# A change to a kernel

A Trainium2 kernel in raw Bass. Each change is traced through the code before it is run; then its result is given, and at the end why.

## The inputs

From the reference program:

~~~python
kernel_name = 'mk_prb_d1_jaxref_r4_80b870'
_drawn_inputs = setup_inputs
def setup_inputs(seed: int=0):
    np.random.seed(seed)
    _w = jnp.asarray
    def _L0_attn_setup():
        import jax, jax.numpy as jnp
        import numpy as np
        HEADS = 32
        key = jax.random.key(seed)
        ks = jax.random.split(key, 5)
        H = 1024
        B, S = (2, 512)
        w_scale = 1.0 / np.sqrt(H)
        return {'x': jax.random.normal(ks[0], (B, S, H), dtype=jnp.float32), 'attn_qkvw': jax.random.normal(ks[1], (H, 3 * H), dtype=jnp.float32) * w_scale, 'attn_qkvb': jax.random.normal(ks[2], (3 * H,), dtype=jnp.float32) * 0.02, 'attn_ow': jax.random.normal(ks[3], (H, H), dtype=jnp.float32) * w_scale, 'attn_ob': jax.random.normal(ks[4], (H,), dtype=jnp.float32) * 0.02}
    _L0_attn_in = _L0_attn_setup()
    def _L0_ffn_setup():
        import jax, jax.numpy as jnp
        import numpy as np
        IN_F = 1024
        OUT_F = 1024
        RANK = 8
        NUM_EXPERTS = 64
        TOP_K = 16
        ROUTER_DIM = 16
        ALPHA = 32
        SCALING = ALPHA / TOP_K
        BOTTLENECK = NUM_EXPERTS * RANK
        key = jax.random.key(seed)
        ks = jax.random.split(key, 5)
        x = jax.random.normal(ks[0], (4, 1024, IN_F), dtype=jnp.float32)
        bound_a = float(np.sqrt(6.0 / IN_F))
        A_w = jax.random.uniform(ks[1], (BOTTLENECK, IN_F), jnp.float32, -bound_a, bound_a)
        B_w = jax.random.normal(ks[2], (OUT_F, BOTTLENECK), dtype=jnp.float32) * 0.02
        Wq_w = jax.random.normal(ks[3], (ROUTER_DIM, IN_F), dtype=jnp.float32) * 0.02
        keys = jax.random.normal(ks[4], (NUM_EXPERTS, ROUTER_DIM), dtype=jnp.float32) * 0.01
        return {'x': x, 'A_w': A_w, 'B_w': B_w, 'Wq_w': Wq_w, 'keys': keys}
    _L0_ffn_in = _L0_ffn_setup()
    _d = {'L0_attn_x': _L0_attn_in['x'], 'L0_attn_attn_qkvw': _L0_attn_in['attn_qkvw'], 'L0_attn_attn_qkvb': _L0_attn_in['attn_qkvb'], 'L0_attn_attn_ow': _L0_attn_in['attn_ow'], 'L0_attn_attn_ob': _L0_attn_in['attn_ob'], 'L0_ffn_A_w': _L0_ffn_in['A_w'], 'L0_ffn_B_w': _L0_ffn_in['B_w'], 'L0_ffn_Wq_w': _L0_ffn_in['Wq_w'], 'L0_ffn_keys': _L0_ffn_in['keys']}
    _x0 = _d['L0_attn_x']
    _d['L0_attn_x'] = jax.random.normal(jax.random.fold_in(jax.random.key(seed), 1), (1, 2048, 1024), dtype=_x0.dtype)
    del _x0
    return _d
def setup_inputs(seed=0):
    import zlib
    import numpy as np
    out = dict(_drawn_inputs(seed))
    spreads = {}
    factors = {'L0_attn_attn_qkvb': 2.833, 'L0_attn_attn_ob': 2.885}
    for name, (base, spread) in spreads.items():
        noise = np.random.default_rng([zlib.crc32(name.encode()), seed]).standard_normal(out[name].shape)
        drawn = base * np.exp(spread * noise) if base else spread * noise
        out[name] = jnp.asarray(drawn.astype(out[name].dtype))
    for name, factor in factors.items():
        out[name] = (out[name] * factor).astype(out[name].dtype)
    return out
~~~

## The kernel

This version passes the check below. Parts that the changes do not touch are left out, as marked.

~~~python
from contextlib import ExitStack
import concourse.bass as bass
from concourse import mybir
F32 = mybir.dt.float32
F32R = mybir.dt.float32r
ALU = mybir.AluOpType
ACT = mybir.ActivationFunctionType
AX_X = mybir.AxisListType.X
P = 128
T = 2048
D = 1024
HEADS = 32
HD = D // HEADS
SCALE = HD ** -0.5
EPS = 1e-5
KT = D // P
TT = T // P
NQ = 512
QB = T // NQ
CHUNK = NQ // P
EXPERTS = 64
RANK = 8
BOTTLENECK = EXPERTS * RANK
ROUTER = 16
SCALING = 2.0
LOWEST = -3.0e38
ROUTER_BLOCK = 0
QK_BLOCKS = 2 * D // P
Z_BLOCKS = BOTTLENECK // P
# ... lines 30 to 35 stand in the diff
V_SLOTS = 4
PACK = 3 * HD
BASE_TILE = 0
CHAIN_TILES = [3, 6, 9, 12, 14]
POOL_TILES = [1, 2, 4, 5, 7, 8, 10, 11, 13, 15]
POOL_ORDER = [2, 3, 4, 5, 6, 7, 8, 9, 10, 11, 12, 13, 15, 14]
LAST_CHAIN_TILES = [3, 6, 9]
LAST_POOL_TILES = [1, 2, 4, 5, 7, 8, 10]
LAST_POOL_ORDER = [2, 3, 4, 5, 6, 7, 8, 9, 10]
LAST_ONES_TILES = [11, 12, 13, 14, 15]
LAST = HEADS - 1
SLOTS = 3
RING = 8
LEAD = 4
TRANSPOSED_AT = TT - LEAD + 1
WIDE_FROM = (HEADS - 2, TT - LEAD)
SUMS_AT, RECIPROCAL_AT = 6, 9
OUT_KT = KT + Z_BLOCKS
READY_KT = OUT_KT - 1
FIRST_KT = 4
EARLY = 6
def wait(eng, sem, value):
    if isinstance(value, int) and value <= 0:
        return
    eng.wait_ge(sem, value)
def project_inputs(nc, x, wcat, wv, vb, keys_t, qk_scr, v_scr, gate_scr, cz_scr, ehi, qk0, part_max0):
    with ExitStack() as ctx:
        def sb(name, shape, dt=F32):
            return ctx.enter_context(nc.sbuf_tensor(name, shape, dt))
        def sem(name):
# ... lines 66 to 72 stand in the diff
        stage = sb("stage", [P, 2 * T])
        ident = sb("ident", [P, P])
        keys = sb("keys", [ROUTER, EXPERTS])
        vbias = sb("vbias", [P, D])
        stats = sb("stats", [P, CHUNK, 2, 6])
        mv = sb("mv", [P, CHUNK, 2])
        std = sb("std", [P, CHUNK, 2])
        top = sb("top", [P, TT, 16])
        gsum = sb("gsum", [P, TT, 2])
        row_max0 = sb("first_row_max", [P, TT])
        neg_max0 = sb("first_neg_max", [TT, P])
        ps = ctx.enter_context(nc.psum_tensor("ps_a", [P, 8, NQ], F32))
        ps_flat = ps[:, :, :].rearrange("p b n -> p (b n)")
        x_in = stage[:, :].rearrange("p (s d) -> p s d", s=CHUNK)
        xn = ehi[:, :, :].rearrange("p u (v d) -> p (u v) d", v=2)
        qr_t = elo[0:ROUTER, 1, :]
        sc_flat = stage[:, T:T + TT * EXPERTS]
        sc = sc_flat.rearrange("p (t e) -> p t e", e=EXPERTS)
        left_flat = stage[:, T + TT * EXPERTS:T + 2 * TT * EXPERTS]
        left = left_flat.rearrange("p (t e) -> p t e", e=EXPERTS)
        gate_t = stage[0:EXPERTS, 0:T]
        gates = stage[:, :].rearrange("p (u t) -> p u t", u=2)
        x_loaded = [sem(f"x_loaded{i}") for i in range(CHUNK)]
# ... lines 96 to 109 left out
        wlo_done = sem("wlo_done")
# ... lines 111 to 113 left out
        stored = [sem("stored0"), sem("stored1")]
# ... lines 115 to 126 left out
        vlo_done = sem("vlo_done")
# ... lines 128 to 130 left out
        ones0_done = sem("ones0_done")
# ... lines 132 to 143 left out
        def v_slot(w, n):
            r = n % V_SLOTS
            return w[:, 1 - r // 2, r % 2 * NQ:(r % 2 + 1) * NQ]
        def v_step(n):
            return (KT - 1 + V_TILES) * (n // KT) + (n % KT + 1 if n % KT < KT - 1 else KT - 1 + V_TILES)
        def v_tile(g, j):
            return (KT - 1 + V_TILES) * g + KT + j
        def v_place(g):
            return divmod(g, TT // V_TILES)
        QK_STORED = 32 * QK_BLOCKS // 2
        V_STORED = 16 * V_GROUPS
        v_out = elo[:, :, :].rearrange("p u (v d) -> p (u v) d", v=CHUNK)
        def transposed(t):
            u = t % 2
            return ps[:, 4 + 2 * u:6 + 2 * u, :].rearrange("p b (k n) -> p (b k) n", n=P)
        def pair(i):
            return [(u, 2 * i + u + 1) for u in range(2)]
        qp0, kp0 = (qk0[:, u, :] for u in range(2))
        def maxima0(q):
            return [divmod(n, QB) for n in range(5 * (q - 2), min(5 * (q - 1), QB * TT))] if q >= 2 else []
        def bank0(t, b):
            return 4 + (QB * t + b) % 4
        block = ctx.enter_context(nc.Block())
# ... lines 167 to 173 stand in the diff
                    sp.dma_start(gates[r::RANK, u, :], gate_scr[16 * b:16 * b + 16, :]) \
                        .then_inc(gates_loaded[u], 16)
            def store_qk(blk, u):
                row = (blk - 1) * P
                for part, ev in ((0, ehi), (1, elo)):
                    sp.dma_start(qk_scr[part, bass.ds(row, P), :], ev[:, u, :]).then_inc(stored[u], 16)
            for t in range(CHUNK):
                sp.dma_start(x_in[:, t, :], x[t * P:(t + 1) * P, :]).then_inc(x_loaded[t], 16)
            load_w(0, 0)
            load_w(1, 1)
            sp.dma_start(keys[:, :], keys_t).then_inc(keys_loaded, 16)
            sp.dma_start(vbias[:, :], vb.partition_broadcast(P)).then_inc(vbias_loaded, 16)
            with sp.Fori(1, QB) as c:
                for t in range(CHUNK):
                    sp.wait_ge(xn_ready, CHUNK * c + t - CHUNK + 1)
                    sp.dma_start(x_in[:, t, :], x[bass.ds((CHUNK * c + t) * P, P), :]).then_inc(x_loaded[t], 16)
            sp.wait_ge(wlo_done, 1)
            load_w(2, 0)
            def after_qk(i):
                for u, blk in pair(i):
                    sp.wait_ge(lo_done, quarter(blk, 3))
                    store_qk(blk, u)
# ... lines 196 to 201 left out
            def load_v(n):
                half, k = v_place(n // KT)[0], n % KT
                sp.dma_start(v_slot(wraw, n), wv[k * P:(k + 1) * P, half * NQ:(half + 1) * NQ]) \
                    .then_inc(vw_loaded[n % V_SLOTS], 16)
            def store_v(q):
# ... lines 207 to 209 left out
                sp.dma_start(v_scr[t * P:(t + CHUNK) * P, half * NQ:(half + 1) * NQ].rearrange("(j p) c -> p j c", p=P),
                             v_out[:, CHUNK * (q % 2):CHUNK * (q % 2 + 1), :]).then_inc(stored[q % 2], 16)
# ... lines 212 to 216 left out
            for n in range(V_SLOTS, V_STEPS):
                sp.wait_ge(vlo_done, n - V_SLOTS + 1)
# ... lines 219 to 223 left out
                if n == V_SLOTS + 3:
                    for u in range(2):
                        sp.wait_ge(stored[u], QK_STORED)
                    for row, dst in ((0, qp0), (D, kp0)):
                        for r, hl in enumerate((0, 0, 1) if row == 0 else (0, 1, 0)):
                            sp.dma_start(dst[r * HD:(r + 1) * HD, :].bitcast(F32), qk_scr[hl, row:row + HD, :]) \
                                .then_inc(kq0_loaded, 16)
                if n % KT == 0 and n // KT >= 2:
                    for q in range(2):
                        store_v(2 * (n // KT) - 4 + q)
            for u in range(2):
                sp.wait_ge(vlo_done, V_STEPS - 2 + 2 * u)
# ... lines 236 to 238 left out
            for b in range(Z_BLOCKS):
                blk, u = Z0 + b, b % 2
                sp.wait_ge(lo_done, quarter(blk, 3))
                for half in range(2):
                    c = slice(half * T // 2, (half + 1) * T // 2)
                    sp.dma_start(cz_scr[b * P:(b + 1) * P, c], elo[:, u, c]).then_inc(stored[u], 16)
                if blk + 2 < BLOCKS:
                    load_w(blk + 2, (u + 1) % 2)
                    load_gates(b + 2, u)
            sp.wait_ge(neg0_ready, 1)
            sp.dma_start(qp0[PACK:PACK + 1, :].bitcast(F32), neg_max0[:, :]).then_inc(negmax0_loaded, 16)
            sp.wait_ge(negmax0_loaded, 16)
            for u in range(2):
                sp.wait_ge(stored[u], QK_STORED + V_STORED + 32 * Z_BLOCKS // 2)
        @block.gpsimd
        def _(pool):
            pool.memset(ident[:, :], 0.0).then_inc(ident_done, 1)
            pool.wait_ge(ident_done, 1)
            pool.affine_select(out=ident[:, :], in_=ident[:, :], compare_op=ALU.not_equal, fill=1.0,
                               base=0, pattern=[[-1, P]], channel_multiplier=1).then_inc(ident_done, 1)
            def split(blk, slot):
                pool.wait_ge(whi_done, blk + 1)
                pool.tensor_tensor(wlo[:, slot, :], wraw[:, slot, 0:KT * P], whi[:, slot, :].bitcast(F32),
                                   ALU.subtract).then_inc(wlo_done, 1)
            split(0, 0)
            with pool.Fori(0, QK_BLOCKS // 2) as i:
                for u, blk in pair(i):
                    split(blk, (u + 1) % 2)
            for n in range(V_STEPS):
# ... lines 268 to 279 stand in the diff
            def transpose_x(c, half):
                for t in (2 * half, 2 * half + 1):
                    n = CHUNK * c + t
                    pe.wait_ge(xn_ready, n + 1)
                    wait(pe, xlo_done, n - 1)
                    for k in range(KT):
                        last = pe.transpose(ps[:, 4 + 2 * (t % 2) + k // 4, (k % 4) * P:(k % 4 + 1) * P],
                                            xn[:, t, k * P:(k + 1) * P], ident[:, :])
                    last.then_inc(xt_ready, 1)
            def project(slot, nb):
                n = 0
                tk = bass.ds(nb * NQ, NQ)
                for k in range(KT):
                    wk = slice(k * P, (k + 1) * P)
                    for w, xx in ((whi, xhi), (whi, xlo), (wlo, xhi)):
                        last = pe.matmul(ps_flat[:, tk], w[:, slot, wk], xx[:, k, tk],
                                         start=(n == 0), stop=(n == 3 * KT - 1))
                        n += 1
                last.then_inc(mm_ready, 1)
            def qk_block(u, blk):
                pe.wait_ge(wlo_done, blk + 1)
                for nb in range(QB):
                    wait(pe, lo_done, quarter(blk - 1, nb))
                    project((u + 1) % 2, nb)
            def first_block(blk, c):
                pe.wait_ge(wlo_done, blk + 1)
# ... lines 306 to 321 left out
            for t in range(TT):
                last = pe.matmul(ps[:, 6 + t // 8, (t % 8) * EXPERTS:(t % 8 + 1) * EXPERTS],
# ... lines 324 to 327 left out
            for t in range(TT):
                last = pe.transpose(ps[0:EXPERTS, 4 + t // 4, (t % 4) * P:(t % 4 + 1) * P], sc[:, t, :], ident[:, :])
            last.then_inc(gtr_ready, 1)
            with pe.Fori(1, QK_BLOCKS // 2) as i:
                for u, blk in pair(i):
                    qk_block(u, blk)
            pe.wait_ge(gate_t_ready, 1)
            for n in range(V_STEPS):
                g, k = divmod(n, KT)
                pe.wait_ge(vlo_done, n + 1)
                for j in range(V_TILES):
                    if k == 0 and g >= 1:
                        pe.wait_ge(v_taken, V_TILES * (g - 1) + j + 1)
                    elif k == 0 and j < QB:
                        pe.wait_ge(lo_done, quarter(Z0 - 1, j))
                    t = V_TILES * v_place(g)[1] + j
                    for i, (xx, w) in enumerate(((xhi, whi), (xlo, whi), (xhi, wlo))):
                        last = pe.matmul(ps[:, j, :], xx[:, k, t * P:(t + 1) * P], v_slot(w, n),
                                         start=(k == 0 and i == 0), stop=(k == KT - 1 and i == 2))
                    if k == KT - 1:
                        last.then_inc(v_ready, 1)
                if k < KT - 1:
                    last.then_inc(v_ready, 1)
            def maximum0(t, b):
# ... lines 352 to 360 stand in the diff
                pe.wait_ge(wlo_done, blk + 1)
                for nb in range(QB):
                    if z == 0:
                        pe.wait_ge(v_taken, V_TILES * (V_GROUPS - 1) + nb + 1)
                    else:
                        pe.wait_ge(lo_done, quarter(blk - 1, nb))
                    left0 = maxima0(QB * z + nb)
                    n = 0
                    for k in range(KT):
                        wk, tk = slice(k * P, (k + 1) * P), slice(nb * NQ, (nb + 1) * NQ)
                        for w, xx in ((whi, xhi), (whi, xlo), (wlo, xhi)):
                            last = pe.matmul(ps[:, nb, :], w[:, (z + 1) % 2, wk], xx[:, k, tk],
                                             start=(n == 0), stop=(n == 3 * KT - 1))
                            n += 1
                        if left0 and k in (0, 2, 3, 5, 6):
                            maximum0(*left0.pop(0))
                    last.then_inc(mm_ready, 1)
            pe.wait_ge(rowmax0_ready, 1)
            pe.wait_ge(max0_free, QB * TT)
            pe.transpose(ps[0:TT, 4, 0:P], row_max0[:, :], ident[:, :]).then_inc(flip0_ready, 1)
        @block.scalar
        def _(act):
            def round_w(blk, slot, loads):
                act.wait_ge(w_loaded[slot], 16 * loads)
                wait(act, mm_ready, product(blk - 2, 3) if not isinstance(blk, int) or blk >= 2 else 0)
                act.activation(whi[:, slot, :], wraw[:, slot, 0:KT * P], ACT.Copy).then_inc(whi_done, 1)
# ... lines 387 to 390 left out
            def round_x(c, half):
                for t in (2 * half, 2 * half + 1):
                    act.wait_ge(xt_ready, CHUNK * c + t + 1)
                    act.activation(xhi[:, :, bass.ds((CHUNK * c + t) * P, P)], transposed(t), ACT.Copy) \
# ... lines 395 to 406 left out
            def q_part(u, blk, nb):
                c = slice(nb * NQ, (nb + 1) * NQ)
                act.wait_ge(mm_ready, product(blk, nb))
                act.activation(ehi[:, u, c].bitcast(F32R), ps[:, nb, :], ACT.Identity,
                               bias=wraw[:, (u + 1) % 2, KT * P:WROW]).then_inc(hi_done, 1)
            def round_v(n):
# ... lines 413 to 417 left out
                act.activation(v_slot(whi, n), v_slot(wraw, n), ACT.Copy).then_inc(vhi_done, 1)
# ... lines 419 to 426 left out
            with act.Fori(1, QK_BLOCKS // 2 - 1) as i:
                for u, blk in pair(i):
                    act.wait_ge(stored[u], 32 * i)
# ... lines 430 to 433 left out
            for u, blk in pair(QK_BLOCKS // 2 - 1):
                act.wait_ge(stored[u], 32 * (QK_BLOCKS // 2 - 1))
# ... lines 436 to 444 left out
            for blk in range(Z0, BLOCKS):
# ... lines 446 to 449 left out
        def _(dve):
# ... lines 451 to 470 left out
            def rest_x(c, half):
                for t in (2 * half, 2 * half + 1):
                    n = CHUNK * c + t
                    dve.wait_ge(xhi_done, n + 1)
                    tok = bass.ds(n * P, P)
                    dve.tensor_tensor(xlo[:, :, tok], transposed(t), xhi[:, :, tok].bitcast(F32), ALU.subtract) \
                        .then_inc(xlo_done, 1)
            def router_query(c):
                dve.wait_ge(mm_ready, product(0, c))
                tok = bass.ds(c * NQ, NQ)
# ... lines 481 to 492 left out
            def rest(u, blk):
                for nb in range(QB):
                    c = slice(nb * NQ, (nb + 1) * NQ)
                    dve.wait_ge(hi_done, hi_count(blk, nb))
                    dve.scalar_tensor_tensor(out=elo[:, u, c].bitcast(F32R), in0=ps[:, nb, :],
                                             scalar=wraw[:, (u + 1) % 2, KT * P:WROW], in1=ehi[:, u, c],
# ... lines 499 to 507 left out
            done(dve.tensor_copy(sc_flat, ps[:, 6:8, :].rearrange("p b n -> p (b n)")))
# ... lines 509 to 538 left out
            dve.tensor_copy(gate_t, ps[0:EXPERTS, 4:8, :].rearrange("p b n -> p (b n)")).then_inc(gate_t_ready, 1)
            with dve.Fori(1, QK_BLOCKS // 2) as i:
                for u, blk in pair(i):
                    dve.wait_ge(stored[u], 32 * i)
                    rest(u, blk)
            dve.wait_ge(vbias_loaded, 16)
            for n in range(V_GROUPS * V_TILES):
# ... lines 546 to 548 left out
                dve.wait_ge(stored[j // CHUNK], QK_STORED + 16 * g)
                dve.tensor_tensor(v_out[:, j, :], ps[:, j, :], vbias[:, half * NQ:(half + 1) * NQ], ALU.add) \
                    .then_inc(v_taken, 1)
            for b in range(Z_BLOCKS):
                blk, u = Z0 + b, b % 2
                dve.wait_ge(stored[u], QK_STORED + V_STORED + 32 * (b // 2))
                dve.wait_ge(gates_loaded[u], 16 * RANK * (b // 2 + 1))
                for nb in range(QB):
                    for t, n in maxima0(QB * b + nb):
                        dve.wait_ge(max0_ready, QB * t + n + 1)
                        dve.tensor_reduce(part_max0[:, t, n:n + 1], ps[:, bank0(t, n), :], AX_X, ALU.max) \
# ... lines 560 to 563 left out
                    c = slice(nb * NQ, (nb + 1) * NQ)
                    dve.wait_ge(mm_ready, quarter(blk, nb))
                    dve.tensor_tensor(elo[:, u, c], ps[:, nb, :], gates[:, u, c], ALU.mult).then_inc(lo_done, 1)
            dve.wait_ge(flip0_ready, 1)
            dve.tensor_scalar(neg_max0[:, :].bitcast(F32R), ps[0:TT, 4, 0:P], -1.0, None, ALU.mult) \
                .then_inc(neg0_ready, 1)
def attend(nc, qk_scr, v_scr, recip_scr, cz_scr, w2, w_early, early_loaded, qk0, part_max0, craw, ready_loaded, tail):
    with ExitStack() as ctx:
        def sb(name, shape, dt=F32):
            return ctx.enter_context(nc.sbuf_tensor(name, shape, dt))
        def sem(name):
            return ctx.enter_context(nc.semaphore(name))
        kp = [qk0[:, 1, :]] + [sb(f"kp{s}", [P, T], F32R) for s in range(1, SLOTS)]
        qp = [qk0[:, 0, :]] + [sb(f"qp{s}", [P, T], F32R) for s in range(1, SLOTS)]
        vh = [sb(f"vh{s}", [P, TT, HD]) for s in range(SLOTS)]
        probs = [sb(f"probs{s}", [P, T]) for s in range(RING)]
        psum_p = [sb(f"psum_p{s}", [P, T]) for s in range(2)]
        psum_q = [sb(f"psum_q{s}", [P, T]) for s in range(2)]
        raw_last, sums_b, recip_b, sums_q, recip_q, last_spread = tail
        raw_ctx = [raw_last if s == LAST % 3 else sb(f"raw_ctx{s}", [P, NQ]) for s in range(3)]
        out_ctx = [sb(f"out_ctx{s}", [P, NQ]) for s in range(2)]
        part_max = [part_max0, sb("part_max1", [P, TT, QB])]
        row_max = [sb(f"row_max{s}", [P, TT]) for s in range(2)]
        neg_max = [sb(f"neg_max{s}", [TT, P]) for s in range(2)]
        ones = sb("ones", [P, HD])
        ident = sb("ident_b", [P, P])
        ps = ctx.enter_context(nc.psum_tensor("ps_b", [P, 8, NQ], F32))
        ST_BANKS, RING_BANKS = 3, 4
# ... lines 592 to 597 stand in the diff
        st_ready = sem("st_ready")
        exp_done = sem("exp_done")
        pv_done = sem("pv_done")
        pool_done = sem("pool_done")
        cleared = sem("cleared")
        chained = [sem("chained0"), sem("chained1")]
        mx_ready = sem("mx_ready")
        mx_free = sem("mx_free")
        rowmax_ready = sem("rowmax_ready")
        neg_ready = sem("neg_ready")
        raw_done = sem("raw_done")
        sum_ready = sem("sum_ready")
        sums_taken = sem("sums_taken")
        sums_spread = sem("sums_spread")
        recip_done = sem("recip_done")
        recip_stored = sem("recip_stored")
        recip_loaded = sem("recip_loaded")
        ctx_ready = sem("ctx_ready")
# ... lines 616 to 621 stand in the diff
                return [(1 + n // 64, n // QB % TT, n % QB) for n in range(first, first + count)] if t else []
            hn, tn = (h + 1, t + LEAD) if t + LEAD < TT else (h + 2, t + LEAD - TT)
            return [(hn, tn, b) for b in range(QB)] if hn < HEADS else []
        ring_order = []
        for h in range(HEADS):
            for t in range(TT):
                ring_order += [("max", *u) for u in maxima_at(h, t)]
                if t == SUMS_AT and h >= 1:
                    ring_order.append(("sum", h - 1, 0, 0))
                if t == TRANSPOSED_AT and h < LAST:
                    ring_order.append(("flip", h + 1, 0, 0))
        ring_order.append(("sum", LAST, 0, 0))
        ring_place = {u: n for n, u in enumerate(ring_order)}
        maxima_until, ready_until = [0], [0]
        for u in ring_order:
            maxima_until.append(maxima_until[-1] + (u[0] == "max"))
            ready_until.append(ready_until[-1] + (u[0] != "sum"))
        def ring_bank(u):
            if u == ("sum", LAST, 0, 0):
                u = ("sum", LAST - 1, 0, 0)
            return RING_BANK + ring_place[u] % RING_BANKS
        all_maxima = maxima_until[-1]
# ... lines 644 to 646 left out
        def st_bank(n):
            if n < first_wide:
                return n % ST_BANKS
            return wide[(n - first_wide) % len(wide)]
        before_in_bank, last_in_bank = [], {}
        for n in range(4 * TT * HEADS):
            before_in_bank.append(last_in_bank.get(st_bank(n)))
            last_in_bank[st_bank(n)] = n
# ... lines 655 to 681 left out
            return t == BASE_TILE
        def slot(h, t):
            return ((TT - 1) * h + t - 1) % RING
        def tile(h, t):
            return psum_q[h % 2] if based(h, t) else probs[slot(h, t)]
        previous = {}
        held = {}
        for h in range(HEADS):
            for t in range(TT):
                if not based(h, t):
                    previous[h, t] = held.get(slot(h, t))
                    held[slot(h, t)] = (h, t)
        block = ctx.enter_context(nc.Block())
        @block.sync
        def _(sp):
            def load_keys(h):
                s, row = h % SLOTS, h * HD + D
                for r, hl in enumerate((0, 1, 0)):
                    sp.dma_start(kp[s][r * HD:(r + 1) * HD, :].bitcast(F32), qk_scr[hl, row:row + HD, :]) \
                        .then_inc(kq_loaded[s], 16)
            def load_queries(h):
                s, row = h % SLOTS, h * HD
# ... lines 704 to 709 stand in the diff
                    .then_inc(v_loaded[s], 16)
            def load_negmax(h):
                s = h % SLOTS
                sp.wait_ge(neg_ready, h)
                sp.dma_start(qp[s][PACK:PACK + 1, :].bitcast(F32), neg_max[h % 2][:, :]).then_inc(negmax_loaded[s], 16)
            def invert_sums(h):
                sp.wait_ge(sums_taken, h + 1)
                for b in range(QB):
                    sp.dma_start(sums_q[b * HD:(b + 1) * HD, :], sums_b[b * HD:b * HD + 1, :]) \
                        .then_inc(sums_spread, 16)
                sp.wait_ge(recip_done, h + 1)
                sp.dma_start(recip_scr.rearrange("(p c) -> p c", p=P), recip_q[:, :]).then_inc(recip_stored, 16)
                sp.wait_ge(recip_stored, 16 * (h + 1))
                for b in range(QB):
                    sp.dma_start(recip_b[b * HD:(b + 1) * HD, :],
                                 recip_scr[b * NQ:(b + 1) * NQ].partition_broadcast(HD)).then_inc(recip_loaded, 16)
            def store_ctx(h):
                for b in range(QB):
                    sp.wait_ge(ctx_ready, h + 1)
                    sp.dma_start(cz_scr[BOTTLENECK + h * HD:BOTTLENECK + (h + 1) * HD, b * NQ:(b + 1) * NQ],
                                 out_ctx[h % 2][b * HD:(b + 1) * HD, :]).then_inc(ctx_stored[h % 2], 16)
            def load_ready_rows():
                for s in range(2):
                    sp.wait_ge(ctx_stored[s], 16 * QB * (4 * (READY_KT - Z_BLOCKS) // 2))
                for u in range(2):
                    sp.dma_start(craw[:, u, 0:READY_KT, :],
                                 cz_scr[0:READY_KT * P, u * P:(u + 1) * P].rearrange("(k p) t -> p k t", p=P)) \
                        .then_inc(ready_loaded[u], 16)
            load_keys(1)
            load_queries(1)
            load_values(0)
            load_values(1)
            load_keys(2)
            load_queries(2)
            load_values(2)
            sp.dma_start(w_early[:, :, :], w2[0:EARLY * P, :].rearrange("(k p) n -> p k n", p=P)) \
                .then_inc(early_loaded, 16)
            for h in range(HEADS):
                if h >= 1:
                    sp.wait_ge(pv_done, TT * h)
                    if h + 2 < HEADS:
                        load_keys(h + 2)
                    if h >= 2:
                        store_ctx(h - 2)
                    if h == LAST:
                        load_ready_rows()
# ... lines 756 to 761 stand in the diff
                if h < LAST:
                    load_negmax(h + 1)
            store_ctx(LAST - 1)
            for s in range(2):
                sp.wait_ge(ctx_stored[s], 16 * QB * (HEADS // 2 - (LAST % 2 == s)))
            sp.wait_ge(sums_taken, HEADS)
            for b in range(QB):
                sp.dma_start(sums_q[b * HD:(b + 1) * HD, :], sums_b[b * HD:b * HD + 1, :]).then_inc(last_spread, 16)
        @block.gpsimd
        def _(pool):
            pool.memset(ident[:, :], 0.0).then_inc(ident_done, 1)
            pool.wait_ge(ident_done, 1)
            pool.affine_select(out=ident[:, :], in_=ident[:, :], compare_op=ALU.not_equal, fill=1.0,
                               base=0, pattern=[[-1, P]], channel_multiplier=1).then_inc(ident_done, 1)
# ... lines 776 to 781 stand in the diff
                n = pool_tiles(h).index(t)
                acc = psum_p[h % 2]
                if n == 1:
                    wait(pool, sum_ready, h - 1)
                else:
                    pool.wait_ge(pool_done, pool_adds(h) + n - 1)
                pool.wait_ge(exp_done, 64 * h + 4 * t + 4)
                first = acc if n > 1 else tile(h, pool_tiles(h)[0])
                pool.tensor_tensor(acc[:, :], first[:, :], tile(h, t)[:, :], ALU.add).then_inc(pool_done, 1)
            def normalise(h):
                pool.wait_ge(raw_done, h + 1)
                pool.wait_ge(recip_loaded, 16 * QB * (h + 1))
                wait(pool, ctx_stored[h % 2], 16 * QB * (h // 2))
                pool.tensor_tensor(out_ctx[h % 2][:, :], raw_ctx[h % 3][:, :], recip_b[:, :], ALU.mult) \
                    .then_inc(ctx_ready, 1)
            def chain(h, t):
                if t == chain_tiles(h)[0]:
                    pool.wait_ge(pv_done, TT * h + BASE_TILE + 1)
                wait(pool, chained[h % 2], chain_count(h, t) - 16)
                pool.wait_ge(exp_done, 64 * h + 4 * t + 4)
                pool.sem_inc(cleared, 1)
                pool.dma_start(psum_q[h % 2][:, :], tile(h, t)[:, :], accum_op=ALU.add) \
                    .then_inc(chained[h % 2], 16)
            for h in range(HEADS):
                if h >= 2:
                    normalise(h - 2)
                for t in LAST_POOL_ORDER if h == LAST else POOL_ORDER:
                    if h == LAST and t == LAST_POOL_TILES[-1]:
                        normalise(LAST - 1)
                    if t in chain_tiles(h):
                        chain(h, t)
                    else:
                        add(h, t)
        @block.tensor
        def _(pe):
            def scores_t(h, t, b):
                n = 64 * h + 4 * t + b
                s = h % SLOTS
                if before_in_bank[n] is not None:
# ... lines 821 to 836 stand in the diff
                    pe.wait_ge(ident_done, 2)
                pe.wait_ge(rowmax_ready, h)
                wait_ring(pe, u)
                pe.transpose(ps[0:TT, ring_bank(u), 0:P], row_max[h % 2][:, :], ident[:, :]).then_inc(mx_ready, 1)
            def values(h, t):
                pe.wait_ge(exp_done, 64 * h + 4 * t + 4)
                if t == 0:
                    pe.wait_ge(v_loaded[h % SLOTS], 16 * (h // SLOTS + 1))
                    wait(pe, raw_done, h)
                for b in range(QB):
                    last = pe.matmul(ps[b * HD:(b + 1) * HD, PV_BANK, :], vh[h % SLOTS][:, t, :],
                                     tile(h, t)[:, b * NQ:(b + 1) * NQ], start=(t == 0), stop=(t == TT - 1))
                last.then_inc(pv_done, 1)
            def sum_of(bank, data, start, stop):
                for b in range(QB):
                    last = pe.matmul(ps[b * HD:(b + 1) * HD, bank, :], ones[:, :], data[:, b * NQ:(b + 1) * NQ],
                                     start=start, stop=stop)
                return last
            def sums(h):
                u = ("sum", h, 0, 0)
                wait_ring(pe, u)
                pe.wait_ge(chained[h % 2], chain_count(h, CHAIN_TILES[-1]))
                sum_of(ring_bank(u), psum_q[h % 2], True, False)
                pe.wait_ge(pool_done, pool_count(h, POOL_TILES[-1]))
                sum_of(ring_bank(u), psum_p[h % 2], False, True).then_inc(sum_ready, 1)
            def last_sums(t):
# ... lines 863 to 865 left out
                if t in LAST_ONES_TILES:
                    sum_of(ring_bank(u), tile(LAST, t), t == LAST_ONES_TILES[0], False)
# ... lines 868 to 886 left out
            for h in range(HEADS):
                if h >= 1:
                    pe.wait_ge(ones_done, SLOTS)
                    pe.wait_ge(negmax_loaded[h % SLOTS], 16 * loads(h))
# ... lines 891 to 898 left out
            bank = ring_bank(("sum", LAST, 0, 0))
# ... lines 900 to 904 left out
        def _(act):
            def take_raw(h):
                act.wait_ge(pv_done, TT * (h + 1))
                wait(act, ctx_ready, h - 2)
                act.activation(raw_ctx[h % 3][:, :], ps[:, PV_BANK, :], ACT.Copy).then_inc(raw_done, 1)
            def take_sums(h):
                act.wait_ge(sum_ready, h + 1)
                wait(act, sums_spread, 16 * QB * h)
                act.activation(sums_b[:, :], ps[:, ring_bank(("sum", h, 0, 0)), :], ACT.Copy).then_inc(sums_taken, 1)
# ... lines 914 to 925 left out
            for h in range(HEADS):
                for t in range(TT):
                    wait_tile(h, t)
                    for b in range(QB):
                        n = 64 * h + 4 * t + b
                        act.wait_ge(st_ready, n + 1)
                        act.activation(tile(h, t)[:, b * NQ:(b + 1) * NQ], ps[:, st_bank(n), :],
# ... lines 933 to 936 left out
                        take_sums(h - 1)
            take_raw(LAST)
            take_sums(LAST)
        @block.vector
        def _(dve):
            def take_max(hn, tn, b):
                u = ("max", hn, tn, b)
                dve.wait_ge(mx_ready, ready_count(u))
                dve.tensor_reduce(part_max[hn % 2][:, tn, b:b + 1], ps[:, ring_bank(u), :], AX_X, ALU.max) \
                    .then_inc(mx_free, 1)
            def take_transposed(h):
                u = ("flip", h, 0, 0)
                if h >= 3:
                    dve.wait_ge(negmax_loaded[(h - 2) % SLOTS], 16 * loads(h - 2))
                dve.wait_ge(mx_ready, ready_count(u))
                dve.tensor_scalar(neg_max[h % 2][:, :].bitcast(F32R), ps[0:TT, ring_bank(u), 0:P], -1.0, None,
                                  ALU.mult).then_inc(neg_ready, 1)
            def reciprocal(h):
                dve.wait_ge(sums_spread, 16 * QB * (h + 1))
                wait(dve, recip_stored, 16 * h)
                dve.reciprocal(recip_q[:, :], sums_q[:, :]).then_inc(recip_done, 1)
            def row_maxima(h):
# ... lines 959 to 964 stand in the diff
                        take_max(*u)
                    if t == RECIPROCAL_AT and h >= 1:
                        reciprocal(h - 1)
                    if (h + 1, TT - 1, QB - 1) in maxima_at(h, t):
                        row_maxima(h + 1)
                    if t == TRANSPOSED_AT and h < LAST:
                        take_transposed(h + 1)
def project_output(nc, x, w2, bias, cz_scr, w_early, early_loaded, ehi, recip_scr, craw, ready_loaded, tail, out):
    with ExitStack() as ctx:
        def sb(name, shape, dt=F32):
            return ctx.enter_context(nc.sbuf_tensor(name, shape, dt))
        def sem(name):
            return ctx.enter_context(nc.semaphore(name))
        whi = sb("w2hi", [P, OUT_KT, D], F32R)
        wlo = sb("w2lo", [P, OUT_KT, D], F32R)
        w_late = sb("w2_late", [P, OUT_KT - EARLY, D])
        raw_last, sums_b, recip_b, sums_q, recip_q, last_spread = tail
        chi = sb("chi", [P, 2, OUT_KT, P], F32R)
        clo = sb("clo", [P, 2, OUT_KT, P], F32R)
        xt, res = (ehi[:, i, :].rearrange("p (u d) -> p u d", u=2) for i in range(2))
        ob = sb("ob", [P, D])
        ps = ctx.enter_context(nc.psum_tensor("ps_c", [P, 8, NQ], F32))
        w_loaded = [sem(f"w2_loaded{k}") for k in range(EARLY, OUT_KT)]
        whi_done = sem("w2hi_done")
        wlo_done = sem("w2lo_done")
# ... lines 990 to 1014 left out
        def _(sp):
            def load(i, u):
                tok = bass.ds((2 * i + u) * P, P)
# ... lines 1018 to 1028 left out
            for b in range(QB):
                sp.dma_start(recip_b[b * HD:(b + 1) * HD, :],
                             recip_scr[b * NQ:(b + 1) * NQ].partition_broadcast(HD)).then_inc(last_recip_loaded, 16)
# ... lines 1032 to 1034 left out
            for b in range(QB):
                sp.dma_start(cz_scr[BOTTLENECK + LAST * HD:BOTTLENECK + HEADS * HD, b * NQ:(b + 1) * NQ],
                             sums_b[b * HD:(b + 1) * HD, :]).then_inc(last_stored, 16)
# ... lines 1038 to 1044 left out
            with sp.Fori(0, TT // 2 - 1) as i:
                for u in range(2):
# ... lines 1047 to 1050 left out
                    sp.dma_start(out[bass.ds((2 * i + u) * P, P), :], res[:, u, :]).then_inc(out_stored[u], 16)
# ... lines 1052 to 1068 left out
        def _(pe):
            def tile(i, u, first=False):
# ... lines 1071 to 1075 left out
                for k in range(OUT_KT):
# ... lines 1077 to 1081 left out
                    if first and u == 0:
                        pe.wait_ge(whi_done, k + 1)
                        pe.wait_ge(wlo_done, k + 1)
                    for c, w in ((chi, whi), (chi, wlo), (clo, whi)):
                        for b in range(2):
                            last = pe.matmul(ps[:, 2 * u + b, :], c[:, u, k, :], w[:, k, b * NQ:(b + 1) * NQ],
# ... lines 1088 to 1122 left out
        def _(dve):
# ... lines 1124 to 1132 left out
            def split_w(k):
                dve.wait_ge(whi_done, k + 1)
                dve.tensor_tensor(wlo[:, k, :], raw_w(k), whi[:, k, :].bitcast(F32), ALU.subtract) \
                    .then_inc(wlo_done, 1)
            def finish(i, u):
# ... lines 1138 to 1140 left out
                dve.tensor_tensor(res[:, u, :], ps[:, 2 * u:2 * u + 2, :].rearrange("p b n -> p (b n)"),
# ... lines 1142 to 1162 left out
def build(nc, x, wcat, wv, vb, keys_t, w2, bias, out):
# ... lines 1164 to 1168 left out
    with ExitStack() as ctx:
        with nc.sbuf_tensor("ehi", [P, 2, T], F32) as ehi:
            pass
        qk0 = ctx.enter_context(nc.sbuf_tensor("qk0", [P, 2, T], F32R))
        part_max0 = ctx.enter_context(nc.sbuf_tensor("part_max0", [P, TT, QB], F32))
        project_inputs(nc, x, wcat, wv, vb, keys_t, qk_scr, v_scr, gate_scr, cz_scr, ehi, qk0, part_max0)
# ... lines 1175 to 1178 left out
        tail = [ctx.enter_context(nc.sbuf_tensor(n, [P, w], F32))
                for n, w in (("raw_last", NQ), ("sums_b", NQ), ("recip_b", NQ), ("sums_q", T // P), ("recip_q", T // P))]
        tail.append(ctx.enter_context(nc.semaphore("last_spread")))
        attend(nc, qk_scr, v_scr, recip_scr, cz_scr, w2, w_early, early_loaded, qk0, part_max0, craw, ready_loaded, tail)
        project_output(nc, x, w2, bias, cz_scr, w_early, early_loaded, ehi, recip_scr, craw, ready_loaded, tail, out)
def kernel(**inputs):
# ... lines 1185 to 1193 left out
    wcat = np.zeros((BLOCKS, P, WROW), np.float32)
    wcat[:, :, :KT * P] = cols.reshape(KT, P, BLOCKS, P).transpose(2, 1, 0, 3).reshape(BLOCKS, P, KT * P)
    wcat[1:Z0, :, KT * P] = qkvb[:2 * D].reshape(Z0 - 1, P)
    arrays = {
        "x": x,
        "wcat": wcat,
# ... lines 1200 to 1211 left out
~~~

## The check

Each version is built for the chip and then run in the instruction-level simulator with its race detector on. The run must end, and the outputs must be finite and agree with the reference within bounds. A version can fail by a data race, a semaphore race, a deadlock, NaN or inf, wrong values, a read of memory that it has not written, or a refusal by the build. The simulator fills memory that was never written with NaN and refuses most reads of bytes that still belong to an earlier tile.

## Change 1, to the kernel above

~~~diff
--- before.py
+++ after.py
@@ -30,6 +30,7 @@
 Z0 = 1 + QK_BLOCKS
 BLOCKS = Z0 + Z_BLOCKS
 WROW = KT * P + 1
+WSLOT = (KT * P // HD + 1) * HD
 V_TILES = 8
 V_GROUPS = (D // NQ) * (TT // V_TILES)
 V_STEPS = V_GROUPS * KT
@@ -66,7 +67,7 @@
             return ctx.enter_context(nc.semaphore(name))
         xhi = sb("xhi", [P, KT, T], F32R)
         xlo = sb("xlo", [P, KT, T], F32R)
-        wraw = sb("wraw", [P, 2, WROW])
+        wraw = sb("wraw", [P, 2, WSLOT])
         whi = sb("whi", [P, 2, KT * P], F32R)
         wlo = sb("wlo", [P, 2, KT * P], F32R)
         elo = sb("elo", [P, 2, T])
@@ -167,7 +168,7 @@
         @block.sync
         def _(sp):
             def load_w(blk, slot):
-                sp.dma_start(wraw[:, slot, :], wcat[bass.ds(blk, 1), :, :].rearrange("a p n -> (a p) n")) \
+                sp.dma_start(wraw[:, slot, 0:WROW], wcat[bass.ds(blk, 1), :, :].rearrange("a p n -> (a p) n")) \
                     .then_inc(w_loaded[slot], 16)
             def load_gates(b, u):
                 for r in range(RANK):
@@ -268,12 +269,16 @@
                 pool.wait_ge(vhi_done, n + 1)
                 pool.tensor_tensor(v_slot(wlo, n), v_slot(wraw, n), v_slot(whi, n).bitcast(F32), ALU.subtract) \
                     .then_inc(vlo_done, 1)
+                if n == KT:
+                    for u in range(2):
+                        pool.wait_ge(stored[u], QK_STORED)
+                    pool.wait_ge(vlo_done, n + 1)
+                    pool.memset(qk0[PACK:P, :, :].bitcast(F32), 0.0).then_inc(ones0_done, 1)
+                    pool.wait_ge(ones0_done, 1)
+                    pool.memset(kp0[PACK:PACK + 1, :].bitcast(F32), 1.0).then_inc(ones0_done, 1)
+                    pool.wait_ge(ones0_done, 2)
             for blk in range(Z0, BLOCKS):
                 split(blk, blk % 2)
-            pool.wait_ge(wlo_done, BLOCKS)
-            pool.wait_ge(stored[1], QK_STORED)
-            pool.memset(kp0[PACK:PACK + 1, :].bitcast(F32), 1.0).then_inc(ones0_done, 1)
-            pool.wait_ge(ones0_done, 1)
         @block.tensor
         def _(pe):
             pe.wait_ge(ident_done, 2)
@@ -352,9 +357,10 @@
                 n = QB * t + b
                 if n == 0:
                     pe.wait_ge(kq0_loaded, 16 * 6)
+                    pe.wait_ge(ones0_done, 2)
                     pe.wait_ge(v_taken, V_TILES * V_GROUPS)
                 wait(pe, max0_free, n - 3)
-                pe.matmul(ps[:, bank0(t, b), :], qp0[0:PACK, t * P:(t + 1) * P], kp0[0:PACK, b * NQ:(b + 1) * NQ],
+                pe.matmul(ps[:, bank0(t, b), :], qp0[:, t * P:(t + 1) * P], kp0[:, b * NQ:(b + 1) * NQ],
                           start=True, stop=True).then_inc(max0_ready, 1)
             for z in range(Z_BLOCKS):
                 blk = Z0 + z
@@ -592,6 +598,7 @@
         RING_BANK, PV_BANK = 3, 7
         ident_done = sem("b_ident_done")
         ones_done = sem("ones_done")
+        zero_done = sem("zero_done")
         kq_loaded = [sem(f"kq_loaded{s}") for s in range(SLOTS)]
         v_loaded = [sem(f"v_loaded{s}") for s in range(SLOTS)]
         negmax_loaded = [sem(f"negmax_loaded{s}") for s in range(SLOTS)]
@@ -616,6 +623,8 @@
         ctx_stored = [sem("ctx_stored0"), sem("ctx_stored1")]
         def loads(h):
             return h // SLOTS + (1 if h % SLOTS else 0)
+        def kq_count(h):
+            return 16 * (7 * loads(h) - (1 if h % SLOTS else 0))
         def maxima_at(h, t):
             if h == 0:
                 first, count = (6 * (t - 1), 6) if t < 6 else (30 + 5 * (t - 6), 5)
@@ -704,6 +713,10 @@
                 for r, hl in enumerate((0, 0, 1)):
                     sp.dma_start(qp[s][r * HD:(r + 1) * HD, :].bitcast(F32), qk_scr[hl, row:row + HD, :]) \
                         .then_inc(kq_loaded[s], 16)
+            def clear_row(h):
+                s = h % SLOTS
+                sp.dma_start(qp[s][PACK:PACK + 1, :].bitcast(F32), kp[s][PACK + 1:PACK + 2, :].bitcast(F32)) \
+                    .then_inc(kq_loaded[s], 16)
             def load_values(h):
                 s = h % SLOTS
                 sp.dma_start(vh[s][:, :, :], v_scr[:, h * HD:(h + 1) * HD].rearrange("(t p) c -> p t c", p=P)) \
@@ -756,6 +769,7 @@
                     if h + 2 < HEADS:
                         sp.wait_ge(pv_done, TT * h + 4)
                         load_queries(h + 2)
+                        clear_row(h + 2)
                     invert_sums(h - 1)
                     if h + 2 < HEADS:
                         load_values(h + 2)
@@ -776,6 +790,7 @@
             pool.memset(ones[:, :], 1.0).then_inc(ones_done, 1)
             for s in range(1, SLOTS):
                 pool.wait_ge(ones_done, s)
+                pool.wait_ge(zero_done, 2 * s)
                 pool.memset(kp[s][PACK:PACK + 1, :].bitcast(F32), 1.0).then_inc(ones_done, 1)
             pool.wait_ge(ones_done, SLOTS)
             def add(h, t):
@@ -821,16 +836,18 @@
                     pe.wait_ge(exp_done, before_in_bank[n] + 1)
                 elif n >= ST_BANKS:
                     pe.wait_ge(mx_free, all_maxima)
-                pe.matmul(ps[:, st_bank(n), :], kp[s][0:PACK + 1, t * P:(t + 1) * P],
-                          qp[s][0:PACK + 1, b * NQ:(b + 1) * NQ], start=True, stop=True).then_inc(st_ready, 1)
+                pe.matmul(ps[:, st_bank(n), :], kp[s][:, t * P:(t + 1) * P],
+                          qp[s][:, b * NQ:(b + 1) * NQ], start=True, stop=True).then_inc(st_ready, 1)
             def scores(hn, tn, b):
                 s = hn % SLOTS
                 u = ("max", hn, tn, b)
                 wait_ring(pe, u)
                 if tn == 0 and b == 0:
-                    pe.wait_ge(kq_loaded[s], 16 * 6 * loads(hn))
-                pe.matmul(ps[:, ring_bank(u), :], qp[s][0:PACK, tn * P:(tn + 1) * P],
-                          kp[s][0:PACK, b * NQ:(b + 1) * NQ], start=True, stop=True).then_inc(mx_ready, 1)
+                    pe.wait_ge(kq_loaded[s], kq_count(hn))
+                    if hn == 1:
+                        pe.wait_ge(ones_done, SLOTS)
+                pe.matmul(ps[:, ring_bank(u), :], qp[s][:, tn * P:(tn + 1) * P],
+                          kp[s][:, b * NQ:(b + 1) * NQ], start=True, stop=True).then_inc(mx_ready, 1)
             def transpose_max(h):
                 u = ("flip", h, 0, 0)
                 if h == 1:
@@ -959,6 +976,9 @@
                 dve.wait_ge(mx_free, 64 * h)
                 dve.tensor_reduce(row_max[h % 2][:, :], part_max[h % 2][:, :, :], AX_X, ALU.max) \
                     .then_inc(rowmax_ready, 1)
+            for s in range(1, SLOTS):
+                for rows in (kp[s], qp[s]):
+                    dve.memset(rows[PACK:P, :].bitcast(F32), 0.0).then_inc(zero_done, 1)
             for h in range(HEADS):
                 for t in range(TT):
                     for u in maxima_at(h, t):
~~~

### Trace

1. Hunks in order.
 - `WSLOT` = (1024//32 + 1)*32 = 1056, a new constant.
 - `wraw` becomes [P, 2, 1056] instead of [P, 2, 1025].
 - `load_w` writes columns 0:1025.
 - The Pool V loop at n == KT = 8 waits on `stored[0..1]` and `vlo_done`, zeroes `qk0[96:128, :, :]`, then sets `kp0` row 96 to 1.0. The old memset at the end of the Pool stream goes, with its waits.
 - `maximum0` waits `ones0_done` 2 and contracts over 128 rows.
 - `zero_done` is a new semaphore.
 - `kq_count(h)` is a new count.
 - `clear_row` is a DMA from `kp[s]` row 97 to `qp[s]` row 96, counted on `kq_loaded[s]`, and is called after `load_queries(h + 2)`.
 - Pool waits `zero_done` 2*s before the ones memsets.
 - `scores_t` and `scores` contract over 128 rows, with new waits.
 - DVE zeroes rows 96..127 of kp1, qp1, kp2 and qp2.

2. `wraw`. Readers take `0:KT * P`, `KT * P:WROW`, or `v_slot` columns below 1024. Columns 1025..1055 are never written. Does anything printed read them? The bias operand stops at `WROW`, so no.

3. Space in the first phase, bytes per partition. xhi and xlo 131072; wraw 8448; whi and wlo 16384; elo and stage 32768; ident 512; keys 256; vbias 4096; stats 192; mv and std 64; top 1024; gsum 128; row_max0 64; neg_max0 512; qk0 16384; part_max0 256. The total is 212160. The Trainium skill's SBUF page gives 224 KiB less 16 KiB of descriptor scratch, about 212,800. The margin is about 650 bytes, and the growth was 248. It fits unless something unseen takes more.

4. `ehi` is opened and closed at once, then `qk0` of equal size is allocated, so they very likely share bytes. Can the zeroing at n = 8 hit live `ehi` data? The last users of `ehi` in `project_inputs` are the Q/K blocks: ACT writes it, DVE reads it in `rest`, and `store_qk` reads it after `lo_done`. Each block adds 32 to its `stored[u]`; 8 blocks per u give 256 = `QK_STORED` = 32*16//2. Pool waits 256 on both. Could V stores supply part of that 256? The first `store_v` is at SP n = 16, and SP itself waits `stored[u]` >= 256 at n = 7, so no V increment can substitute. The printed V and Z code uses `elo`, not `ehi`.

5. Deadlock at that Pool wait? SP passes its own `stored` wait at n = 7, for which it needs only `vlo_done` >= 4. Pool has issued nine V subtractions before blocking. The Q/K stores must therefore be issued before SP's n = 7 point, and they depend on Q/K matmuls that precede PE's V loop. No cycle. `vlo_done` >= 9 is Pool's own completed increment.

6. The `kq0` DMAs write rows 0..95, the Pool memsets rows 96..127: disjoint. The second memset overlaps the first in `kp0` row 96; `pool.wait_ge(ones0_done, 1)` separates them. A 32-partition start at 96 and an SBUF write by GpSimd are ordinary operands.

7. Removed waits: `wlo_done` BLOCKS, `stored[1]`, `ones0_done` 1. PE waits `wlo_done` blk + 1 for the last block, so the last split is observed. The memset moved earlier and has its own waits. Nothing printed depended on the old position.

8. `maximum0`, n = 0: rows 0..95 come from `kq0_loaded` 96, rows 96..127 from `ones0_done` 2. Row 96 contributes 0*1; rows 97..127 contribute 0*0. At n = 63 the row is still zero, because the negated-max DMA into `qp0` row 96 waits `neg0_ready`, which follows `flip0_ready`, which PE issues after `max0_free` >= 64. That chain also orders Pool's zeroing before this DMA, through PE's wait.

9. Attend, slots 1 and 2. DVE issues kp1, qp1, kp2, qp2, with `zero_done` 1..4. Pool waits 2 before kp1 row 96 and 4 before kp2 row 96. All increments come from one engine in its FIFO order, so 2 means both slot-1 memsets. PE's first maximum of head 1 waits `ones_done` >= 3, which implies `zero_done` >= 4, covering qp1, qp2 and all zero rows. Head 2 begins inside head 0's loop (80 units issued, 64 for head 1), after PE has passed that wait. Pool's and DVE's early instructions wait on nothing from PE, so no cycle. The `load_keys` and `load_queries` DMAs touch only rows 0..95.

10. Does `kq_count` match the DMAs? Head 1: slot 1 gets 3+3 with no clear; 7*1-1 = 6. Head 2: 6. Head 3: slot 0's first load in this phase, 3+3+1 = 7, and `loads(3)` = 1 with no subtraction gives 7. Head 4: 6+7 = 13 = 14-1. Head 6: 14. Head 31 (slot 1, `loads` 11): 6 + 10*7 = 76 = 77-1. Exact everywhere; each wait is for the full count, so partial completions cannot satisfy it.

11. `clear_row(h + 2)` overwrites row 96 of slot (h-1) % 3. At h = 1, does head 0 still need its negated maximum? SP has waited `pv_done` >= 16 and then 20; PE's values for head 0 need its exponentials, and so its score matmuls, to be finished. At h = 29 the slot belongs to head 28, with `pv_done` >= 464 = 16*29; same result. The previous negmax DMA into the row was waited by PE through `negmax_loaded`.

12. Can the clear DMA land after the new negmax? One queue does not order these two writes. `load_negmax(h)` waits `neg_ready` h, which follows `rowmax_ready` h, all maxima of head h, and PE's `kq_count(h)` wait including the clear. Closed. Heads 1 and 2 have no clear: DVE's own memset precedes its `neg_ready`.

13. The clear's source, `kp[s]` row 97: slot 0 was zeroed in the first block, slots 1 and 2 by DVE, and SP reaches them through `pv_done` from PE, which passed `ones_done`. No one rewrites rows 97..127; `load_keys` stops at row 95. The source and destination are one partition by 2048 floats in F32 views, so no cast.

14. `scores_t`: row 96 carries 1 * negated maximum, and rows 97..127 are zero for each slot. `before_in_bank` and the ring banks are unchanged; output sizes stay 512 floats, one bank.

15. Weighing: no fault found. The riskiest new access is the early zeroing of `qk0` on bytes shared with `ehi`, closed by `pool.wait_ge(stored[u], QK_STORED)` for both u. Next is the row-96 clear, closed by the `kq_count(hn)` wait. The remaining doubt is the small space margin and unseen uses of `ehi`. The forecast is that the version passes.

Verdict before the run: it passes the check (chance of passing: 87 in 100).

### Result

The version passed the check.

## Why change 1 passed

A near version failed with a data race:

~~~text
RaceCondition: Serialization hazard (Pool instruction with Q7 core 6 writing SBUF partitions 96-111 then Pool instruction with Q7 core 0 writing SBUF partitions 96-111): the earlier instruction is Pool instruction #64 and engine Pool is only synchronized with Pool instructions through #63 when the current instruction issues; two Q7 cores both reading, or both writing, the same 16 SBUF partitions at the same time can corrupt data and hang the Pool engine (seen on trn2 hardware). Make the Pool engine wait for the earlier instruction's completion before it issues the current one.
Earlier instruction:
[cut]
~~~

From that version to this one:

~~~diff
--- before.py
+++ after.py
@@ -600,5 +600,4 @@
         ones_done = sem("ones_done")
         zero_done = sem("zero_done")
-        row_cleared = sem("row_cleared")
         kq_loaded = [sem(f"kq_loaded{s}") for s in range(SLOTS)]
         v_loaded = [sem(f"v_loaded{s}") for s in range(SLOTS)]
@@ -789,10 +788,9 @@
             pool.affine_select(out=ident[:, :], in_=ident[:, :], compare_op=ALU.not_equal, fill=1.0,
                                base=0, pattern=[[-1, P]], channel_multiplier=1).then_inc(ident_done, 1)
+            pool.memset(ones[:, :], 1.0).then_inc(ones_done, 1)
             for s in range(1, SLOTS):
-                pool.memset(kp[s][PACK:P, :].bitcast(F32), 0.0).then_inc(zero_done, 1)
-            for s in range(1, SLOTS):
-                pool.wait_ge(zero_done, SLOTS - 1)
+                pool.wait_ge(ones_done, s)
+                pool.wait_ge(zero_done, 2 * s)
                 pool.memset(kp[s][PACK:PACK + 1, :].bitcast(F32), 1.0).then_inc(ones_done, 1)
-            pool.memset(ones[:, :], 1.0).then_inc(ones_done, 1)
             pool.wait_ge(ones_done, SLOTS)
             def add(h, t):
@@ -849,5 +847,4 @@
                     if hn == 1:
                         pe.wait_ge(ones_done, SLOTS)
-                        pe.wait_ge(row_cleared, SLOTS - 1)
                 pe.matmul(ps[:, ring_bank(u), :], qp[s][:, tn * P:(tn + 1) * P],
                           kp[s][:, b * NQ:(b + 1) * NQ], start=True, stop=True).then_inc(mx_ready, 1)
@@ -981,5 +978,6 @@
                     .then_inc(rowmax_ready, 1)
             for s in range(1, SLOTS):
-                dve.memset(qp[s][PACK:P, :].bitcast(F32), 0.0).then_inc(row_cleared, 1)
+                for rows in (kp[s], qp[s]):
+                    dve.memset(rows[PACK:P, :].bitcast(F32), 0.0).then_inc(zero_done, 1)
             for h in range(HEADS):
                 for t in range(TT):
~~~

The place most easily broken is a change of start partition between neighbouring Pool instructions. Cores are counted from the operand's start, so core 6 of a start-0 operand and core 0 of a start-96 operand both serve partitions 96-111. The Trainium skill's GPSIMD page says consecutive Pool instructions are no barrier between cores; the message supplies the rule that two cores both reading, or both writing, the same 16 partitions need a completion wait.

In the near version, `pool.memset(kp[s][PACK:P, :].bitcast(F32), 0.0)` directly follows the start-0 `affine_select` on `ident`, with no wait. That is likely the reported pair, since it gives core 6 and then core 0; the message names no lines. Its later `ones` memset, right after the start-96 row memset, is a reverse pair with no wait (not run separately).

Here DVE clears the rows, and Pool's `ones` memset starts at 0 like the `affine_select`. `pool.wait_ge(ones_done, s)` then precedes each start-96 memset, and `pool.wait_ge(ones_done, SLOTS)` precedes the first `add`. In `project_inputs`, `pool.wait_ge(vlo_done, n + 1)` guards the way into the start-96 memsets and `pool.wait_ge(ones0_done, 2)` the way out. `zero_done` separately orders DVE's zeros before Pool's ones.

On a chip. No chip run of this version is shown, and a pass in the simulator leaves that open.

The trace in hindsight. The forecast was right. Steps 8 to 13 decided it by closing data order and counts, but no step tested the Q7 core overlap; step 6 looked at "rows 96..127: disjoint" and the row-96 overwrite, and step 9 left `ones_done` s unquoted. Step 11 is false at h = 1 in "was waited by PE through `negmax_loaded`": head 0's row is waited by `sp.wait_ge(negmax0_loaded, 16)`. The space sum recounts to 212160, margin about 650. Steps 3 and 4 rested on left-out lines for further allocations and further uses of `ehi`; the pass settles that the build found space and that the run met no race there.

To carry over. When a memset on a partition slice starting at 96 is added or moved on Pool beside full-height Pool work, check for a completion wait on both sides of it, even if the tensors differ, because different cores then serve the same 16 partitions.
